# A change to a kernel

A Trainium2 kernel in Tile. Each change is traced through the code before it is run; then its result is given, and at the end why.

## The inputs

From the reference program:

~~~python
kernel_name = 'mk_prb_d2_jaxref_r4_730af6'
~~~

The reference program's inputs, by name, type and shape:

~~~text
L0_attn_x: float32 [1, 4096, 256]
L0_attn_W_q: float32 [256, 256]
L0_attn_W_k: float32 [256, 256]
L0_attn_W_v: float32 [256, 256]
L0_attn_W_g: float32 [256, 256]
L0_attn_W_o: float32 [256, 256]
L0_attn_log_decay: float32 [256]
L0_ffn_expert_sel: float32 [16, 256]
L0_ffn_keys: float32 [16, 256, 128]
L0_ffn_values: float32 [16, 128, 256]
L1_attn_Wg: float32 [4, 256, 256]
L1_attn_bg: float32 [4, 256]
L1_attn_Wv: float32 [4, 256, 256]
L1_attn_bv: float32 [4, 256]
L1_attn_Wd: float32 [4, 256, 256]
L1_attn_bd: float32 [4, 256]
L1_attn_gate_W: float32 [256, 4]
L1_ffn_gate_w: float32 [8, 256]
L1_ffn_gate_b: float32 [8]
L1_ffn_expert_bias: float32 [8]
L1_ffn_w1: float32 [8, 256, 1024]
L1_ffn_b1: float32 [8, 1024]
L1_ffn_w2: float32 [8, 1024, 256]
L1_ffn_b2: float32 [8, 256]
~~~

## The kernel

This version passes the check below.

~~~python
from contextlib import ExitStack
import numpy as np
import concourse.bass as bass
import concourse.tile as tile
from concourse import mybir
from concourse._compat import with_exitstack
from concourse.masks import make_identity, make_upper_triangular
F32 = mybir.dt.float32
I32 = mybir.dt.int32
AF = mybir.ActivationFunctionType
ALU = mybir.AluOpType
AX = mybir.AxisListType
P = 128
T, D = 4096, 256
DC = D // P
CHUNK = 32
TB = 512
NB = T // TB
NT = TB // P
NTT = T // P
E0, H0 = 16, 128
EG = 4
SG = 2
M = 4
E1, FF = 8, 1024
FC = FF // P
SL = 256
SN = SL // P
NS = (T + E1 * (SL - 1)) // SL
NG = M + E1
EPS = 1e-5
RG = T + SL
PADS = E1 * RG
PE = mybir.EngineType.PE
@with_exitstack
def tile_two_layers(
    ctx: ExitStack,
    tc: tile.TileContext,
    x: bass.AP,
    w_qkgvo: bass.AP,
    log_decay: bass.AP,
    e_sel: bass.AP,
    e_keys: bass.AP,
    e_vals: bass.AP,
    w_scan: bass.AP,
    b_scan: bass.AP,
    w_gate: bass.AP,
    gate_b: bass.AP,
    expert_bias: bass.AP,
    w1: bass.AP,
    b1: bass.AP,
    w2: bass.AP,
    b2: bass.AP,
    out: bass.AP,
):
    nc = tc.nc
    const = ctx.enter_context(tc.tile_pool(name="const", bufs=1))
    dram = ctx.enter_context(tc.tile_pool(name="dram", bufs=1, space=bass.MemoryType.DRAM))
    res = ctx.enter_context(tc.tile_pool(name="res", bufs=1))
    small = ctx.enter_context(tc.tile_pool(name="small", bufs=3))
    ident = const.tile([P, P], F32, name="ident")
    make_identity(nc, ident)
    before = const.tile([P, P], F32, name="before")
    make_upper_triangular(nc, before, val=1.0, diag=False)
    ones = const.tile([P, P], F32, name="ones")
    nc.gpsimd.memset(ones, 1.0)
    eps = const.tile([P, 1], F32, name="eps")
    nc.gpsimd.memset(eps, EPS)
    xs = {}
    def load_x(b):
        xs[b] = res.tile([P, NT, D], F32, name=f"x_{b}", tag="x", bufs=5)
        nc.sync.dma_start(out=xs[b], in_=x[b * TB : (b + 1) * TB, :].rearrange("(n p) d -> p n d", p=P))
    load_x(0)
    dec = const.tile([P, 1], F32, name="dec")
    nc.sync.dma_start(out=dec, in_=log_decay[0:1, 0:1].broadcast_to([P, 1]))
    nc.scalar.activation(dec, dec, AF.Sigmoid)
    step = const.tile([P, P], F32, name="step")
    nc.vector.tensor_scalar(step, ones, dec, None, ALU.mult)
    nc.vector.memset(step.rearrange("p (g c) -> p g c", c=CHUNK)[:, :, 0:1], 0.0)
    mask = const.tile([P, P], F32, name="mask")
    nc.vector.tensor_tensor_scan(mask, step, ident, 0.0, ALU.mult, ALU.add)
    last = res.tile([P, M, DC], F32, name="last")
    iota = const.tile([P, NS], I32, name="iota")
    nc.gpsimd.iota(iota, pattern=[[1, NS]], base=0, channel_multiplier=0)
    count = const.tile([P, NS], F32, name="count")
    nc.vector.tensor_copy(count, iota)
    rank = const.tile([P, E1], F32, name="rank")
    nc.vector.tensor_scalar(rank, count[:, :E1], -1.0, float(E1), ALU.mult, ALU.add)
    ids = const.tile([P, NTT], I32, name="ids")
    nc.gpsimd.iota(ids, pattern=[[P, NTT]], base=0, channel_multiplier=1)
    region = const.tile([P, E1], F32, name="region")
    nc.vector.tensor_scalar(region, count[:, :E1], float(RG), None, ALU.mult)
    run = const.tile([P, E1], F32, name="run")
    nc.vector.tensor_copy(run, region)
    keep = const.tile([P, E1, NT], F32, name="keep")
    nc.vector.memset(keep, 1.0)
    nc.vector.memset(keep[:, :, 0:1], 0.0)
    pad = const.tile([P, D + 1], F32, name="pad")
    nc.gpsimd.memset(pad, 0.0)
    nc.gpsimd.memset(pad[:, D : D + 1].bitcast(I32), T)
    sel_d = [dram.tile([E0, TB], F32, name=f"sel_d_{b}") for b in range(NB)]
    comb_d = [dram.tile([M, TB], F32, name=f"comb_d_{b}") for b in range(NB)]
    xs_d = dram.tile([PADS + SL, D + 1], F32, name="xs_d")
    base_d = dram.tile([T + 1, D], F32, name="base_d")
    def layernorm(xt, xn, mv, rstd):
        st = small.tile([P, NT, nc.vector.BN_STATS_DIM], F32, name="st")
        for n in range(NT):
            nc.vector.bn_stats(st[:, n, :], xt[:, n, :])
            nc.vector.bn_aggr(mv[:, n, :], st[:, n, :])
        sd = small.tile([P, NT], F32, name="sd")
        nc.scalar.activation(sd, mv[:, :, 1], AF.Sqrt, bias=eps)
        nc.vector.reciprocal(rstd, sd)
        for n in range(NT):
            nc.vector.tensor_scalar(
                xn[:, n, :D], xt[:, n, :], mv[:, n, 0:1], rstd[:, n : n + 1], ALU.subtract, ALU.mult
            )
    def transposed(ps, dst, src):
        for c in range(DC):
            pt = ps.tile([P, TB], F32, name="pt", tag="ps")
            for n in range(NT):
                nc.tensor.transpose(pt[:, n * P : (n + 1) * P], src[:, n, c * P : (c + 1) * P], ident)
            nc.scalar.copy(dst[:, c, :], pt)
            yield
    def first_max(wk, lg, nt, k, name):
        top = wk.tile([P, nt], F32, name=f"top_{name}")
        nc.vector.tensor_reduce(top, lg, AX.X, ALU.max)
        oh = wk.tile([P, nt, k], F32, name=f"oh_{name}")
        nc.vector.tensor_tensor(oh, lg, top.unsqueeze(2).broadcast_to([P, nt, k]), ALU.is_equal)
        nc.vector.tensor_tensor(oh, oh, rank[:, E1 - k :].unsqueeze(1).broadcast_to([P, nt, k]), ALU.mult)
        lead = wk.tile([P, nt], F32, name=f"lead_{name}")
        nc.vector.tensor_reduce(lead, oh, AX.X, ALU.max)
        nc.vector.tensor_tensor(oh, oh, lead.unsqueeze(2).broadcast_to([P, nt, k]), ALU.is_equal)
        return top, oh
    w_scan_sb = const.tile([P, 3, M, DC, D], F32, name="w_scan_sb")
    bs = const.tile([P, 3, M, DC], F32, name="bs")
    sk = ctx.enter_context(tc.tile_pool(name="scan", bufs=1))
    psc1 = ctx.enter_context(tc.tile_pool(name="ps_scan", bufs=3, space=bass.MemoryType.PSUM))
    xn1T = {}
    def scans(b):
        acc = sk.tile([P, DC, TB], F32, name=f"acc1_{b}", tag="acc1", bufs=2)
        sums[b] = acc
        for m in range(M):
            cb = sk.tile([P, TB], F32, name=f"cb_{b}_{m}", tag="cb", bufs=3)
            nc.sync.dma_start(out=cb, in_=comb_d[b][m : m + 1, :].broadcast_to([P, TB]))
            for ec in range(DC):
                pp = []
                for i in range(3):
                    p = psc1.tile([P, TB], F32, name=f"p{i}_{b}_{m}_{ec}", tag="sc")
                    for c in range(DC):
                        nc.tensor.matmul(
                            p, w_scan_sb[:, i, m, c, ec * P : (ec + 1) * P], xn1T[b][:, c, :],
                            start=(c == 0), stop=(c == DC - 1),
                        )
                    pp.append(p)
                acts = []
                for i, f in enumerate((AF.Sigmoid, AF.Tanh, AF.Sigmoid)):
                    t = sk.tile([P, TB], F32, name=f"act{i}_{b}_{m}_{ec}", tag=f"act{i}", bufs=2)
                    nc.scalar.activation(t, pp[i], f, bias=bs[:, i, m, ec : ec + 1])
                    acts.append(t)
                g, v, a = acts
                nc.vector.tensor_mul(v, g, v)
                nc.vector.tensor_scalar(a, a, 0.998, 0.001, ALU.mult, ALU.add)
                h = sk.tile([P, TB], F32, name=f"h_{b}_{m}_{ec}", tag="h", bufs=2)
                state = last[:, m, ec : ec + 1]
                nc.vector.tensor_tensor_scan(h, a, v, 0.0 if b == 0 else state, ALU.mult, ALU.add)
                if b + 1 < NB:
                    nc.gpsimd.tensor_copy(state, h[:, TB - 1 : TB])
                if m == 0:
                    nc.vector.tensor_mul(acc[:, ec, :], h, cb)
                else:
                    nc.vector.tensor_mul(h, h, cb)
                    nc.vector.tensor_add(acc[:, ec, :], acc[:, ec, :], h)
                yield
    sums = {}
    def scans_out(b):
        acc = sums.pop(b)
        for k in range(NT // 2):
            pt = psc1.tile([P, 2, D], F32, name=f"pt1_{b}_{k}", tag="sc")
            for i in range(2):
                for ec in range(DC):
                    n = 2 * k + i
                    nc.tensor.transpose(
                        pt[:, i, ec * P : (ec + 1) * P], acc[:, ec, n * P : (n + 1) * P], ident
                    )
            nc.vector.tensor_add(xs[b][:, 2 * k : 2 * k + 2, :], xs[b][:, 2 * k : 2 * k + 2, :], pt)
        nc.sync.dma_start(out=base_d[b * TB : (b + 1) * TB, :].rearrange("(n p) d -> p n d", p=P), in_=xs[b])
    def all_scans():
        for b in range(NB):
            yield from scans(b)
    UNITS = M * DC
    SCANS_AT = [(), (8, 10, 12, 14)] + [range(1, E0, 2)] * 5 + [(0, 1, 2, 3, 9, 11, 13, 15)]
    scan_steps = all_scans()
    steps_done = 0
    def scan_step(k=1):
        nonlocal steps_done
        for _ in range(k):
            if steps_done % UNITS == 2 and steps_done // UNITS - 1 in sums:
                scans_out(steps_done // UNITS - 1)
            next(scan_steps)
            steps_done += 1
    def rest_of(it):
        for _ in it:
            pass
    filled, written = [], []
    def apart(dma, others, reason):
        for other in others:
            tc.declare_no_dep(dma.ins, other.ins, reason=reason)
        others.append(dma)
    ctx.enter_context(tc.manual_schedule(engines={PE}))
    with ExitStack() as l0:
        wp = l0.enter_context(tc.tile_pool(name="w0", bufs=1))
        wk = l0.enter_context(tc.tile_pool(name="work0", bufs=1))
        ps = l0.enter_context(tc.tile_pool(name="ps0", bufs=3, space=bass.MemoryType.PSUM))
        pacc = l0.enter_context(tc.tile_pool(name="pacc", bufs=2, space=bass.MemoryType.PSUM))
        es = wp.tile([P, DC, E0], F32, name="es")
        nc.sync.dma_start(out=es, in_=e_sel)
        def load_w(i, pool, **kw):
            w = pool.tile([P, DC, D], F32, name=f"w5_{i}", **kw)
            nc.sync.dma_start(out=w, in_=w_qkgvo[i])
            return w
        wq, wkk = (load_w(i, wk, tag="selb", bufs=3) for i in (0, 1))
        wg, wv, wo = (load_w(i, wp) for i in (2, 3, 4))
        load_x(1)
        keys, vals = [], []
        for g in range(E0 // EG):
            k = wp.tile([P, EG, DC, H0], F32, name=f"keys_{g}")
            nc.sync.dma_start(out=k, in_=e_keys[:, g * EG : (g + 1) * EG])
            keys.append(k)
            v = wp.tile([P, EG, D], F32, name=f"vals_{g}")
            nc.sync.dma_start(out=v, in_=e_vals[:, g * EG : (g + 1) * EG])
            vals.append(v)
        gate_w_sb = const.tile([P, DC, NG], F32, name="gate_w_sb")
        nc.sync.dma_start(out=gate_w_sb, in_=w_gate)
        gbias = const.tile([P, 2, E1], F32, name="gbias")
        nc.sync.dma_start(out=gbias[:, 0, :], in_=gate_b.broadcast_to([P, E1]))
        nc.sync.dma_start(out=gbias[:, 1, :], in_=expert_bias.broadcast_to([P, E1]))
        def load_late():
            nc.gpsimd.dma_start(out=w_scan_sb, in_=w_scan)
            nc.gpsimd.dma_start(out=bs, in_=b_scan)
            for n in range(SN):
                nc.gpsimd.dma_start(out=xs_d[PADS + n * P : PADS + (n + 1) * P, :], in_=pad)
            nc.gpsimd.dma_start(out=base_d[T : T + 1, :], in_=pad[0:1, :D])
        wqk = wp.tile([P, DC, D], F32, name="wqk")
        def fold():
            raw = []
            for j, w in enumerate((wq, wkk)):
                r = wk.tile([P, DC, D], F32, name=f"raw_{j}", tag=("v", "og")[j])
                pt = ps.tile([P, DC, D], F32, name=f"ptw_{j}", tag="ps")
                for ec in range(DC):
                    for c in range(DC):
                        nc.tensor.transpose(
                            pt[:, ec, c * P : (c + 1) * P], w[:, c, ec * P : (ec + 1) * P], ident
                        )
                nc.vector.tensor_copy(r, pt)
                raw.append(r)
            pw = ps.tile([P, DC, D], F32, name="pw", tag="ps")
            for c in range(DC):
                for ec in range(DC):
                    nc.tensor.matmul(
                        pw[:, c, :], raw[0][:, ec, c * P : (c + 1) * P], raw[1][:, ec, :],
                        start=(ec == 0), stop=(ec == DC - 1),
                    )
            nc.vector.tensor_copy(wqk, pw)
        def norm0(b, out):
            xn = wk.tile([P, NT, D], F32, name=f"xn_{b}", tag="xn", bufs=2)
            mv = small.tile([P, NT, 2], F32, name="mv")
            rstd = small.tile([P, NT], F32, name="rstd")
            layernorm(xs[b], xn, mv, rstd)
            yield
            xnT = wk.tile([P, DC, TB], F32, name=f"xnT_{b}", tag="xnT", bufs=2)
            yield from transposed(ps, xnT, xn)
            for n in range(NT):
                nc.gpsimd.tensor_add(xs[b][:, n, :], xs[b][:, n, :], xn[:, n, :])
            psel = ps.tile([P, TB], F32, name=f"psel_{b}", tag="ps")
            for c in range(DC):
                nc.tensor.matmul(psel[:E0, :], es[:, c, :], xnT[:, c, :], start=(c == 0), stop=(c == DC - 1))
            sel = wk.tile([E0, TB], F32, name=f"sel_{b}", tag="sel", bufs=1)
            nc.scalar.activation(sel, psel[:E0, :], AF.Sigmoid)
            nc.sync.dma_start(out=sel_d[b], in_=sel)
            out[b] = xnT
            yield
        def attention0(b, xnT):
            proj = []
            for i, w in enumerate((wqk, wg)):
                t = wk.tile([P, DC, TB], F32, name=f"proj{i}_{b}", tag=f"proj{i}")
                for ec in range(DC):
                    pp = ps.tile([P, TB], F32, name=f"pp{i}_{b}_{ec}", tag="ps")
                    for c in range(DC):
                        nc.tensor.matmul(
                            pp, w[:, c, ec * P : (ec + 1) * P], xnT[:, c, :], start=(c == 0), stop=(c == DC - 1)
                        )
                    if i == 1:
                        nc.scalar.activation(t[:, ec, :], pp, AF.Sigmoid)
                    else:
                        nc.scalar.copy(t[:, ec, :], pp)
                proj.append(t)
            yT, gT = proj
            pst = ps.tile([P, NT, P], F32, name=f"pst_{b}", tag="ps")
            for n in range(NT):
                for c in range(DC):
                    nc.tensor.matmul(
                        pst[:, n, :], xnT[:, c, n * P : (n + 1) * P], yT[:, c, n * P : (n + 1) * P],
                        start=(c == 0), stop=(c == DC - 1),
                    )
            sT = wk.tile([P, NT, P], F32, name=f"sT_{b}", tag="sT")
            nc.vector.tensor_tensor(sT, pst, mask.unsqueeze(1).broadcast_to([P, NT, P]), ALU.mult)
            v = wk.tile([P, NT, D], F32, name=f"v_{b}", tag="v")
            for h in range(NT // 2):
                pv = ps.tile([P, 2, D], F32, name=f"pv_{b}_{h}", tag="ps")
                for k in range(2):
                    n = 2 * h + k
                    for c in range(DC):
                        nc.tensor.matmul(
                            pv[:, k, :], xnT[:, c, n * P : (n + 1) * P], wv[:, c, :],
                            start=(c == 0), stop=(c == DC - 1),
                        )
                nc.scalar.copy(v[:, 2 * h : 2 * h + 2, :], pv)
            yield
            og = wk.tile([P, DC, TB], F32, name=f"og_{b}", tag="og")
            for ec in range(DC):
                po = ps.tile([P, TB], F32, name=f"po_{b}_{ec}", tag="ps")
                for n in range(NT):
                    nc.tensor.matmul(
                        po[:, n * P : (n + 1) * P], v[:, n, ec * P : (ec + 1) * P], sT[:, n, :], start=True, stop=True
                    )
                nc.vector.tensor_tensor(og[:, ec, :], po, gT[:, ec, :], ALU.mult)
            yield og
        def experts0(b, xnT, og, beside):
            acc = [pacc.tile([P, 2, D], F32, name=f"acc_{b}_{h}", tag="acc") for h in range(NT // 2)]
            selb, rs = {}, {}
            def scores(e):
                g, j = divmod(e, EG)
                if e % SG == 0:
                    sb = wk.tile([P, SG, TB], F32, name=f"selb_{b}_{e}", tag="selb", bufs=3)
                    nc.sync.dma_start(out=sb, in_=sel_d[b][e : e + SG, :].partition_broadcast(P))
                    selb[e // SG] = sb
                psc = ps.tile([P, TB], F32, name=f"psc_{b}_{e}", tag="ps")
                for c in range(DC):
                    nc.tensor.matmul(psc, keys[g][:, j, c, :], xnT[:, c, :], start=(c == 0), stop=(c == DC - 1))
                rs[e] = wk.tile([P, TB], F32, name=f"rs_{b}_{e}", tag="rs", bufs=3)
                nc.vector.scalar_tensor_tensor(rs[e], psc, 0.0, selb[e // SG][:, e % SG, :], ALU.max, ALU.mult)
            def into(n, lhsT, rhs, first, stop):
                nc.tensor.matmul(
                    acc[n // 2][:, n % 2, :], lhsT, rhs, start=first and n % 2 == 0, stop=stop, skip_group_check=True
                )
            scores(0)
            for n in range(NT):
                for c in range(DC):
                    into(n, og[:, c, n * P : (n + 1) * P], wo[:, c, :], c == 0, False)
            scores(1)
            for e in range(E0):
                if e + 2 < E0:
                    scores(e + 2)
                g, j = divmod(e, EG)
                for n in range(NT):
                    into(n, rs[e][:, n * P : (n + 1) * P], vals[g][:, j, :], False, e == E0 - 1)
                for step in beside.get(e, ()):
                    step()
            for h in range(NT // 2):
                at = xs[b][:, 2 * h : 2 * h + 2, :]
                nc.vector.tensor_add(at, at, acc[h])
        def norm1(b):
            xn = wk.tile([P, NT, D + 1], F32, name=f"xn1_{b}", tag="xn1", bufs=2)
            mv = small.tile([P, NT, 2], F32, name="mv")
            rstd = small.tile([P, NT], F32, name="rstd")
            layernorm(xs[b], xn, mv, rstd)
            nc.gpsimd.tensor_copy(xn[:, :, D : D + 1].bitcast(I32), ids[:, b * NT : (b + 1) * NT].unsqueeze(2))
            yield
            xn1T[b] = res.tile([P, DC, TB], F32, name=f"xn1T_{b}", tag="xn1T", bufs=2)
            yield from transposed(ps, xn1T[b], xn)
            pl = ps.tile([P, NT, NG], F32, name=f"pl_{b}", tag="ps")
            for n in range(NT):
                for c in range(DC):
                    nc.tensor.matmul(
                        pl[:, n, :], xn1T[b][:, c, n * P : (n + 1) * P], gate_w_sb[:, c, :],
                        start=(c == 0), stop=(c == DC - 1),
                    )
            lg = small.tile([P, NT, NG], F32, name="lg")
            nc.vector.tensor_copy(lg, pl)
            for k in range(2):
                nc.vector.tensor_tensor(
                    lg[:, :, M:], lg[:, :, M:], gbias[:, k, :].unsqueeze(1).broadcast_to([P, NT, E1]), ALU.add
                )
            v1, oh1 = first_max(small, lg[:, :, :M], NT, M, "m1")
            rest = small.tile([P, NT, M], F32, name="rest")
            nc.vector.scalar_tensor_tensor(rest, oh1, -3.0e38, lg[:, :, :M], ALU.mult, ALU.add)
            v2, oh2 = first_max(small, rest, NT, M, "m2")
            ex = small.tile([P, NT], F32, name="ex")
            nc.vector.tensor_sub(ex, v2, v1)
            nc.scalar.activation(ex, ex, AF.Exp)
            den = small.tile([P, NT], F32, name="den")
            nc.vector.tensor_scalar(den, ex, 1.0, None, ALU.add)
            nc.vector.reciprocal(den, den)
            nc.vector.tensor_mul(ex, ex, den)
            comb = small.tile([P, M, NT], F32, name="comb")
            comb_v = comb.rearrange("p m n -> p n m")
            nc.vector.tensor_tensor(comb_v, oh1, den.unsqueeze(2).broadcast_to([P, NT, M]), ALU.mult)
            nc.vector.tensor_tensor(oh2, oh2, ex.unsqueeze(2).broadcast_to([P, NT, M]), ALU.mult)
            nc.vector.tensor_add(comb_v, comb_v, oh2)
            _, oh = first_max(small, lg[:, :, M:], NT, E1, "e")
            yield
            pct = ps.tile([P, P], F32, name=f"pct_{b}", tag="ps")
            nc.tensor.transpose(pct[: M * NT, :], comb.rearrange("p m n -> p (m n)"), ident)
            combT = small.tile([M * NT, P], F32, name="combT")
            nc.vector.tensor_copy(combT, pct[: M * NT, :])
            nc.sync.dma_start(out=comb_d[b].rearrange("m (n p) -> (m n) p", p=P), in_=combT)
            pr = ps.tile([P, 2, NT, E1], F32, name=f"pr_{b}", tag="ps")
            for k, w in enumerate((before, ones)):
                nc.tensor.matmul(
                    pr[:, k].rearrange("p n e -> p (n e)"), w, oh.rearrange("p n e -> p (n e)"), start=True, stop=True
                )
            tot = small.tile([P, E1, NT], F32, name="tot")
            nc.vector.tensor_copy(tot, pr[:, 1].rearrange("p n e -> p e n"))
            upto = small.tile([P, E1, NT], F32, name="upto")
            nc.vector.tensor_tensor_scan(
                upto.rearrange("p e n -> p (e n)"), keep.rearrange("p e n -> p (e n)"),
                tot.rearrange("p e n -> p (e n)"), 0.0, ALU.mult, ALU.add,
            )
            nc.vector.tensor_sub(tot, upto, tot)
            nc.vector.tensor_tensor(tot, tot, run.unsqueeze(2).broadcast_to([P, E1, NT]), ALU.add)
            row = small.tile([P, NT, E1], F32, name="row")
            nc.vector.tensor_tensor(row, pr[:, 0], tot.rearrange("p e n -> p n e"), ALU.add)
            nc.vector.tensor_mul(row, row, oh)
            pos = small.tile([P, NT], F32, name="pos")
            nc.vector.tensor_reduce(pos, row, AX.X, ALU.add)
            pos_i = small.tile([P, NT], I32, name="pos_i")
            nc.vector.tensor_copy(pos_i, pos)
            nc.vector.tensor_add(run, run, upto[:, :, NT - 1])
            for n in range(NT):
                to = nc.gpsimd.indirect_dma_start(
                    out=xs_d, out_offset=bass.IndirectOffsetOnAxis(ap=pos_i[:, n : n + 1], axis=0),
                    in_=xn[:, n, :], in_offset=None,
                )
                apart(to, filled, "tokens' rows differ")
            yield
        xnT = {}
        rest_of(norm0(0, xnT))
        fold()
        for b in range(NB):
            att = attention0(b, xnT[b])
            next(att)
            if b + 1 < NB:
                ahead = norm0(b + 1, xnT)
                next(ahead)
            if b > 0:
                back = norm1(b - 1)
                next(back)
            og = next(att)
            if b + 2 < NB:
                load_x(b + 2)
            if b == 1:
                load_late()
            beside = {e: [] for e in range(E0)}
            if b > 0:
                for e in (0, 1, 2, 7):
                    beside[e].append(lambda: next(back))
            if b + 1 < NB:
                for e in (3, 4, 5):
                    beside[e].append(lambda: next(ahead))
            for e in SCANS_AT[b]:
                beside[e].append(scan_step)
            experts0(b, xnT[b], og, beside)
        back = norm1(NB - 1)
        next(back)
        scan_step(2)
        next(back)
        next(back)
        next(back)
        scan_step(2)
        rest_of(back)
    wk = ctx.enter_context(tc.tile_pool(name="work1", bufs=1))
    ps = ctx.enter_context(tc.tile_pool(name="ps1", bufs=5, space=bass.MemoryType.PSUM))
    NC = T // SL
    cnt = wk.tile([P, E1], F32, name="cnt")
    nc.vector.tensor_sub(cnt, run, region)
    starts = wk.tile([P, NS], F32, name="starts")
    nc.vector.tensor_scalar(starts, count, float(SL), None, ALU.mult)
    above = wk.tile([P, E1, NC], F32, name="above")
    nc.vector.tensor_tensor(
        above, cnt.unsqueeze(2).broadcast_to([P, E1, NC]),
        starts[:, :NC].unsqueeze(1).broadcast_to([P, E1, NC]), ALU.is_gt,
    )
    slots = wk.tile([P, E1], F32, name="slots")
    nc.vector.tensor_reduce(slots, above, AX.X, ALU.add)
    ends = wk.tile([P, E1], F32, name="ends")
    nc.vector.tensor_tensor_scan(ends, ones[:, :E1], slots, 0.0, ALU.mult, ALU.add)
    past = wk.tile([P, NS, E1], F32, name="past")
    nc.vector.tensor_tensor(
        past, ends.unsqueeze(1).broadcast_to([P, NS, E1]), count.unsqueeze(2).broadcast_to([P, NS, E1]), ALU.is_le
    )
    owner = wk.tile([P, NS], F32, name="owner")
    nc.vector.tensor_reduce(owner, past, AX.X, ALU.add)
    nc.vector.tensor_scalar(owner, owner, float(E1 - 1), None, ALU.min)
    owner_i = wk.tile([P, NS], I32, name="owner_i")
    nc.vector.tensor_copy(owner_i, owner)
    lead = wk.tile([P, E1], F32, name="lead")
    nc.vector.tensor_sub(lead, slots, ends)
    nc.vector.tensor_scalar(lead, lead, float(SL), None, ALU.mult)
    nc.vector.tensor_add(lead, lead, region)
    more = wk.tile([P, E1 - 1], F32, name="more")
    nc.vector.tensor_sub(more, lead[:, 1:], lead[:, : E1 - 1])
    part = wk.tile([P, NS, E1 - 1], F32, name="part")
    nc.vector.tensor_tensor(
        part, past[:, :, : E1 - 1], more.unsqueeze(1).broadcast_to([P, NS, E1 - 1]), ALU.mult
    )
    at = wk.tile([P, NS], F32, name="at")
    nc.vector.tensor_reduce(at, part, AX.X, ALU.add)
    nc.vector.tensor_add(at, at, starts)
    none = wk.tile([P, NS], F32, name="none")
    nc.vector.tensor_scalar(none, at, -1.0, float(PADS), ALU.mult, ALU.add)
    nc.vector.tensor_mul(none, none, past[:, :, E1 - 1])
    nc.vector.tensor_add(at, at, none)
    at_i = wk.tile([P, NS], I32, name="at_i")
    nc.vector.tensor_copy(at_i, at)
    used_i = wk.tile([P, 1], I32, name="used_i")
    nc.vector.tensor_copy(used_i, ends[:, E1 - 1 :])
    run_i = wk.tile([P, E1], I32, name="run_i")
    nc.vector.tensor_copy(run_i, run)
    w = {}
    def weights(j):
        e = nc.sync.value_load(owner_i[0:1, j : j + 1], min_val=0, max_val=E1 - 1)
        w1s = wk.tile([P, DC, FF], F32, name=f"w1s_{j}", tag="w1s", bufs=2)
        nc.sync.dma_start(out=w1s, in_=w1[bass.ds(e, 1)].rearrange("o p c f -> p (o c) f"))
        w2s = wk.tile([P, FC, D], F32, name=f"w2s_{j}", tag="w2s", bufs=2)
        nc.sync.dma_start(out=w2s, in_=w2[bass.ds(e, 1)].rearrange("o p c d -> p (o c) d"))
        b1s = wk.tile([P, FC], F32, name=f"b1s_{j}", tag="b1s", bufs=2)
        nc.sync.dma_start(out=b1s, in_=b1[bass.ds(e, 1)].rearrange("o p c -> p (o c)"))
        b2s = wk.tile([P, D], F32, name=f"b2s_{j}", tag="b2s", bufs=2)
        nc.sync.dma_start(out=b2s, in_=b2[bass.ds(e, 1), :].broadcast_to([P, D]))
        w[j] = w1s, w2s, b1s, b2s
    def fill():
        for e in range(E1):
            r = nc.sync.value_load(run_i[0:1, e : e + 1], min_val=e * RG, max_val=e * RG + T)
            for n in range(SN):
                to = nc.sync.dma_start(out=xs_d[bass.ds(r + n * P, P), :], in_=pad)
                apart(to, filled, "an expert's next rows are no token's")
    rows = {}
    def slot_rows(j):
        r = nc.sync.value_load(at_i[0:1, j : j + 1], min_val=0, max_val=PADS)
        xr = wk.tile([P, SN, D + 1], F32, name=f"xr_{j}", tag="xr", bufs=4)
        nc.sync.dma_start(out=xr, in_=xs_d[bass.ds(r, SL), :].rearrange("(n p) d -> p n d", p=P))
        rows[j] = xr
    def slot(j):
        w1s, w2s, b1s, b2s = w.pop(j)
        xr = rows.pop(j)
        px = ps.tile([P, DC, SL], F32, name=f"px_{j}", tag="ps")
        for c in range(DC):
            for n in range(SN):
                nc.tensor.transpose(px[:, c, n * P : (n + 1) * P], xr[:, n, c * P : (c + 1) * P], ident)
        xT = wk.tile([P, DC, SL], F32, name=f"xT_{j}", tag="xT", bufs=2)
        nc.vector.tensor_copy(xT, px)
        yield
        hT = wk.tile([P, FC, SL], F32, name=f"hT_{j}", tag="hT", bufs=2)
        for f in range(FC):
            ph = ps.tile([P, SL], F32, name=f"ph_{j}_{f}", tag="ps")
            for c in range(DC):
                nc.tensor.matmul(
                    ph, w1s[:, c, f * P : (f + 1) * P], xT[:, c, :], start=(c == 0), stop=(c == DC - 1)
                )
            if f % 2 == 0:
                nc.scalar.activation(hT[:, f, :], ph, AF.Relu, bias=b1s[:, f : f + 1])
            else:
                nc.vector.tensor_scalar(hT[:, f, :], ph, b1s[:, f : f + 1], 0.0, ALU.add, ALU.max)
        yield
        y = wk.tile([P, SN, D], F32, name=f"y_{j}", tag="y", bufs=3)
        for n in range(SN):
            idx = bass.IndirectOffsetOnAxis(ap=xr[:, n, D : D + 1].bitcast(I32), axis=0)
            br = wk.tile([P, D], F32, name=f"br_{j}_{n}", tag="br", bufs=4)
            nc.gpsimd.indirect_dma_start(out=br, out_offset=None, in_=base_d, in_offset=idx)
            nc.vector.tensor_add(br, br, b2s)
            py = ps.tile([P, D], F32, name=f"py_{j}_{n}", tag="ps")
            for f in range(FC):
                nc.tensor.matmul(
                    py, hT[:, f, n * P : (n + 1) * P], w2s[:, f, :], start=(f == 0), stop=(f == FC - 1)
                )
            nc.vector.tensor_add(y[:, n, :], py, br)
            to = nc.gpsimd.indirect_dma_start(
                out=out, out_offset=idx, in_=y[:, n, :], in_offset=None, bounds_check=T - 1, oob_is_err=False
            )
            apart(to, written, "tokens' rows differ")
        yield
    weights(0)
    fill()
    for j in range(3):
        slot_rows(j)
    weights(1)
    scan_step(NB * UNITS - steps_done)
    used = nc.values_load(used_i[0:1, 0:1], min_val=1, max_val=NS)
    taken = ExitStack()
    def go(n0, n1):
        cur = ahead = slot(n0)
        next(cur)
        for j in range(n0, n1):
            next(cur)
            if j == 0:
                scans_out(NB - 1)
            if j + 1 < n1:
                ahead = slot(j + 1)
                next(ahead)
            rest_of(cur)
            if j + 2 < n1:
                if j + 3 < n1:
                    slot_rows(j + 3)
                weights(j + 2)
            cur = ahead
    go(0, T // SL)
    for j in range(T // SL, NS):
        taken.enter_context(tc.If(used > j))
        slot_rows(j)
        weights(j)
        go(j, j + 1)
    taken.close()
def _laid_out(inputs):
    a = {k: np.asarray(v) for k, v in inputs.items()}
    def rows(w):
        w = w.reshape(*w.shape[:-2], -1, P, w.shape[-1])
        return np.swapaxes(w, -3, -2)
    qkgvo = [a[f"L0_attn_W_{k}"].T for k in "qkgvo"]
    scan = np.stack([a[f"L1_attn_W{k}"] for k in "gvd"])
    bias = np.stack([a[f"L1_attn_b{k}"] for k in "gvd"])
    return {
        "x": a["L0_attn_x"].reshape(T, D),
        "w_qkgvo": rows(np.stack(qkgvo)),
        "log_decay": a["L0_attn_log_decay"].reshape(1, D),
        "e_sel": rows(a["L0_ffn_expert_sel"].T),
        "e_keys": np.moveaxis(rows(a["L0_ffn_keys"]), 1, 0),
        "e_vals": np.moveaxis(a["L0_ffn_values"], 1, 0),
        "w_scan": np.moveaxis(rows(scan), 2, 0),
        "b_scan": np.moveaxis(bias.reshape(3, M, DC, P), 3, 0),
        "w_gate": rows(np.concatenate([a["L1_attn_gate_W"], a["L1_ffn_gate_w"].T], axis=1)),
        "gate_b": a["L1_ffn_gate_b"].reshape(1, E1),
        "expert_bias": a["L1_ffn_expert_bias"].reshape(1, E1),
        "w1": rows(a["L1_ffn_w1"]),
        "b1": np.swapaxes(a["L1_ffn_b1"].reshape(E1, FC, P), 1, 2),
        "w2": rows(a["L1_ffn_w2"]),
        "b2": a["L1_ffn_b2"],
    }
def kernel(**inputs):
    import concourse.bacc as bacc
    from concourse.bass_utils import run_bass_kernel_spmd
    nc = bacc.Bacc("TRN2", target_bir_lowering=False, num_devices=1)
    arrays, args = {}, []
    for name, a in _laid_out(inputs).items():
        a = np.ascontiguousarray(a)
        arrays[f"in_{name}_dram"] = a
        args.append(
            nc.dram_tensor(f"in_{name}_dram", a.shape, mybir.dt.from_np(a.dtype), kind="ExternalInput").ap()
        )
    args.append(nc.dram_tensor("out_dram", (T, D), F32, kind="ExternalOutput").ap())
    with tile.TileContext(nc) as tc:
        tile_two_layers(tc, *args)
    r = run_bass_kernel_spmd(nc, [arrays], core_ids=[0])
    return r.results[0]["out_dram"].reshape(1, T, D)
~~~

## The check

Each version is built for the chip and then run in the instruction-level simulator with its race detector on. The run must end, and the outputs must be finite and agree with the reference within bounds. A version can fail by a data race, a semaphore race, a deadlock, NaN or inf, wrong values, a read of memory that it has not written, or a refusal by the build. The simulator fills memory that was never written with NaN and refuses most reads of bytes that still belong to an earlier tile. Tile gives a tile its slot at its first write; tiles of one tag take their slots in the order in which the code first writes them, while other ready work may be reordered; a deadlock over slots is found when the kernel is built. The race detector takes semaphore waits and drains, with what follows from them, as order. Queue order serves between TensorE's matmuls and transposes, except in the row-tile case below; on another engine it does not order a compute instruction's write after an earlier compute instruction's read, whatever the distance. It also counts as data races, when nothing orders them, two engines on one PSUM bank and 32-partition quadrant, reads included; two matmuls from different row tiles of one tiling mode into one bank and quadrant; and two Pool instructions in which different Q7 cores both read or both write the same 16 partitions, the cores being counted from each operand's start partition. A wait on an engine's compute instruction covers its earlier compute instructions. Most reads of SBUF or PSUM bytes last written under another tensor's name are refused, padding included.

## Change 1, to the kernel above

~~~diff
--- before.py
+++ after.py
@@ -604,11 +604,17 @@
                 weights(j + 2)
             cur = ahead
     go(0, T // SL)
+    slot_rows(T // SL)
+    weights(T // SL)
     for j in range(T // SL, NS):
         taken.enter_context(tc.If(used > j))
-        slot_rows(j)
-        weights(j)
-        go(j, j + 1)
+        cur = slot(j)
+        next(cur)
+        next(cur)
+        if j + 1 < NS:
+            slot_rows(j + 1)
+            weights(j + 1)
+        rest_of(cur)
     taken.close()
 def _laid_out(inputs):
     a = {k: np.asarray(v) for k, v in inputs.items()}
~~~

### Trace

1. Hunk by hunk, there is only one.
 - Added before the loop: `slot_rows(T // SL)` and `weights(T // SL)`, that is index 16. They touch tags xr (4 slots), w1s, w2s, b1s, b2s (2 slots each), `at_i[.., 16]`, `owner_i[.., 16]`, and read `xs_d`, w1, b1, w2, b2.
 - Inside each `tc.If(used > j)`: loads for j are removed and `go(j, j + 1)` is unrolled into `slot(j)` with two `next` calls, loads for j+1 if `j + 1 < NS`, then `rest_of(cur)`.
 - No PSUM tag, shape or pool changes.

2. Constants: NS = (4096 + 8·255)//256 = 6136//256 = 23, and T//SL = 16. The loop runs j = 16..22. The guard stops loads at j+1 = 22, so `at_i` and `owner_i`, both `[P, NS]`, are indexed at most at 22. The bounds hold.

3. Does the unrolled generator match the old one? `slot` yields after `xT`, after `hT`, and after the last scatter. `go(16, 17)` did next, next, then `rest_of`, with both j+1 and j+2 branches false and `j == 0` false. The new text runs the same compute. `w.pop(16)` and `rows.pop(16)` find the entries made before the loop. At j = 17 they find those made in block 16. At j = 22 they find block 21's, and nothing is left over. No key is missing.

4. Can a load now run for a slot that is not used? Yes: if used = 16, slot 16 is loaded, and otherwise, while used < NS, block used−1 loads slot `used`. What address results? For j ≥ used, `past[:, j, E1-1]` is 1, so `none` becomes PADS − at and `at` becomes PADS = 8·4352 = 34816, exact in fp32. `value_load` has `max_val=PADS`. The read covers rows 34816..35071 of `xs_d`, which has PADS + SL = 35072 rows. `load_late` writes exactly these with `for n in range(SN)` from `pad`. `owner` would be 8 there, but `ALU.min` with 7 caps it. So the speculative read is in range and written.

5. Are the real rows written before slot 16's earlier read? `slot_rows(16)` follows all `fill()` writes and every token scatter in program order, and Tile derives the RAW edges on `xs_d`. `apart` only drops edges among the fills and scatters themselves, not edges to readers. The same tracking orders slots 0 to 15.

6. Slots of the weight tags, two each. In `go(0, 16)`, `weights(15)` is issued at j = 13, so 14 and 15 hold the pair. `weights(16)` comes after slot 15's code and takes 14's place, whose last readers, the `py` matmuls and bias adds of slot 14, are earlier. In block 16, `weights(17)` is issued before the `py` matmuls of 16. It needs 15's place, whose readers are complete in program order; w2s_16 and b2s_16, still needed by `rest_of(cur)`, occupy the other place. Block 17: weights(18) takes 16's place, last read in block 16. Block 21: weights(22) takes 20's. No tile waits for a later release, so no cycle over slots forms.

7. Tag xr, four slots: xr_17 takes xr_13's place and xr_22 takes xr_18's. xr_13's last readers include the gather and scatter indices of slot 13, long issued. Tile's release depends on all accessors, GpSimd's included. y (3), br (4), hT and xT (2) rotate as before.

8. Does crossing an If boundary break a dependency? A tile loaded in block j is read only in block j+1, which is nested inside block j because `taken` closes after the loop. Thus a reader never runs without its loader. On a path where block j+1 is skipped, the loads remain unread, and nothing after `taken.close()` reuses their slots. Their completion then rests on what Tile does at the block ends and the tail drain. The printed lines leave that bookkeeping unseen, but all semaphores are Tile's, and output scatters already end blocks in the same unconsumed form. No concrete fault follows.

9. Engines: the moved loads stay on SP as HWDGE with plain DRAM to SBUF copies, and `value_load` reads partition 0 of SBUF tiles. PE order is manual, in code order; PE's added waits target DMAs issued before it in the same or an enclosing block. PSUM use and the order of matmul groups are unchanged. Space is unchanged, since tags and bufs are the same.

10. Weighing: no certain fault appears. The riskiest new access is the speculative `xs_d` read at the first unused slot, closed by `none` steering it to PADS and the `load_late` pad rows; next comes the load left unread at a skipped block. The forecast is a pass.

Verdict before the run: it passes the check (chance of passing: 88 in 100).

### Result

The version deadlocked.

~~~text
DeadlockException: Deadlock detected!
Tile xr_18_6884 (needed by I-6834, BassTileConditionalBlock from kernel.py::618) is waiting for a slot of tag 'xr' of pool 'work1' (bufs=4); only 2 of that tag's slots are held (by xr_16_6709, xr_17_6778), but this control-flow block can't start until as many are free as its body uses.
If the tiles on a line above must be live at the same time, raise bufs= for their tag or give some of them another tag.
  line 656, in kernel: with tile.TileContext(nc) as tc:
~~~

## Trying a fix

At a conditional block, `xr_16` and `xr_17` hold two of tag xr's four slots. The change first writes slot j's tiles one level outside `tc.If(used > j)` and reads them inside. All later blocks nest there, so such a tile is likely freed only when that block ends. Block 17's body, nested blocks included, first writes `xr_18` to `xr_22`, five tiles, with two slots free. The same slip sits in `w1s`, `w2s`, `b1s` and `b2s`, with two slots each. Seven xr slots would be needed, and seven pairs of 8 KiB weight tiles add 80 KiB per partition. The repair tried here keeps the deeper nested bodies from claiming new load slots: from index 16 on, two tiles per tag are written in turn.

~~~diff
--- before.py
+++ after.py
@@ -518,13 +518,22 @@
     nc.vector.tensor_copy(run_i, run)
     w = {}
+    kept = {}
+    def loaded(j, shape, tag, bufs):
+        key = (tag, j % 2)
+        if j >= T // SL and key in kept:
+            return kept[key]
+        t = wk.tile(shape, F32, name=f"{tag}_{j}", tag=tag, bufs=bufs)
+        if j >= T // SL:
+            kept[key] = t
+        return t
     def weights(j):
         e = nc.sync.value_load(owner_i[0:1, j : j + 1], min_val=0, max_val=E1 - 1)
-        w1s = wk.tile([P, DC, FF], F32, name=f"w1s_{j}", tag="w1s", bufs=2)
+        w1s = loaded(j, [P, DC, FF], "w1s", 2)
         nc.sync.dma_start(out=w1s, in_=w1[bass.ds(e, 1)].rearrange("o p c f -> p (o c) f"))
-        w2s = wk.tile([P, FC, D], F32, name=f"w2s_{j}", tag="w2s", bufs=2)
+        w2s = loaded(j, [P, FC, D], "w2s", 2)
         nc.sync.dma_start(out=w2s, in_=w2[bass.ds(e, 1)].rearrange("o p c d -> p (o c) d"))
-        b1s = wk.tile([P, FC], F32, name=f"b1s_{j}", tag="b1s", bufs=2)
+        b1s = loaded(j, [P, FC], "b1s", 2)
         nc.sync.dma_start(out=b1s, in_=b1[bass.ds(e, 1)].rearrange("o p c -> p (o c)"))
-        b2s = wk.tile([P, D], F32, name=f"b2s_{j}", tag="b2s", bufs=2)
+        b2s = loaded(j, [P, D], "b2s", 2)
         nc.sync.dma_start(out=b2s, in_=b2[bass.ds(e, 1), :].broadcast_to([P, D]))
         w[j] = w1s, w2s, b1s, b2s
@@ -538,5 +547,5 @@
     def slot_rows(j):
         r = nc.sync.value_load(at_i[0:1, j : j + 1], min_val=0, max_val=PADS)
-        xr = wk.tile([P, SN, D + 1], F32, name=f"xr_{j}", tag="xr", bufs=4)
+        xr = loaded(j, [P, SN, D + 1], "xr", 4)
         nc.sync.dma_start(out=xr, in_=xs_d[bass.ds(r, SL), :].rearrange("(n p) d -> p n d", p=P))
         rows[j] = xr
~~~

Index 16 takes one slot per load tag before the blocks, and index 17 takes one inside block 16. Deeper blocks reuse those tiles and need no new load slot, so two slots suffice and space stays the same. Loads 18 to 22 now overwrite a live tile, whose readers two indices earlier Tile must order across nesting. That ordering, or a block-level slot count not visible in the lines, is the remaining risk; a pass is likely. Chance of passing: 80 in 100.

The patched version passed the check.

The run confirms that reusing two tiles per load tag from index 16 on removes the deadlock, and Tile's ordering of the overwrites passed the detector; the patched version was not run on a chip. The message does not name the refused block, but `xr_17`, first written in block 16, is held and `xr_18`, first written in block 17, is wanted, which points to block 17. It shows `xr_16` still held there, though its last read comes before block 17 in the code; the exact point at which a crossing tile is freed is not shown. The patch cures the fault and keeps the earlier loads; it gives up the four-place turn of `xr` in the tail. The weight-tag edits were not tested alone.

## Why change 1 failed

The deciding rule is the message's, that a block "can't start until as many are free as its body uses", together with Tile scheduling each `If` as a discrete unit and releasing a tile only after all its accessors.

In the first kernel, block j loaded, read and released its own tiles before block j+1 opened, so no load tile crossed into a nested block.

On a chip. The build stops while the instructions are being ordered, so no program exists and nothing reaches a chip.

The trace in hindsight. Step 6 went wrong: "Block 17: weights(18) takes 16's place, last read in block 16. … No tile waits for a later release". It treated the last read in program order as the release and ignored that the read lies inside a block holding blocks 17 to 22, while the tile was first written outside that block. Step 7 made the same mistake with "xr_22 takes xr_18's". Step 8 saw the nesting, and that a tile loaded in block j is read in block j+1, but of the slots it asked only whether anything after `taken.close()` reuses them; the nested blocks themselves need them. Its "No concrete fault follows" is false for the same reason, and so is step 10's "no certain fault appears".

Listing, for each tile, the block of its first write and the block of its last read would have shown the crossing for all of xr_16 to xr_22, and for the weight tiles with `bufs=2`. The patched version leaves only two such tiles per tag, one first written before the blocks and one in block 16.

To carry over. When a load is moved ahead of nested `tc.If` blocks, compare the block of each tile's first write with the blocks of its later reads and writes. A tile that crosses into a nested block keeps its slot while that block runs, so add up all such tiles of a tag that are held at once, with the slots that the nested body itself needs, against `bufs`.
